# A change to a kernel

A Trainium2 kernel in raw Bass. Each change is traced through the code before it is run; then its result is given, and at the end why.

## The inputs

From the reference program:

~~~python
kernel_name = 'mk_decoder_postln_d1_seqx_r8_180b69'
~~~

The reference program's inputs, by name, type and shape:

~~~text
x: float32 [4, 256, 256]
ctx_2048: float32 [4, 256, 256]
L0_attn_W_K: float32 [16, 128, 256]
L0_attn_W_Q: float32 [16, 128, 256]
L0_attn_W_V: float32 [16, 128, 256]
L0_attn_W_O: float32 [256, 2048]
L0_xattn_q_w: float32 [256, 256]
L0_xattn_q_b: float32 [256]
L0_xattn_k_w: float32 [256, 256]
L0_xattn_k_b: float32 [256]
L0_xattn_v_w: float32 [256, 256]
L0_xattn_v_b: float32 [256]
L0_xattn_k_img_w: float32 [256, 256]
L0_xattn_k_img_b: float32 [256]
L0_xattn_v_img_w: float32 [256, 256]
L0_xattn_v_img_b: float32 [256]
L0_xattn_o_w: float32 [256, 256]
L0_xattn_o_b: float32 [256]
L0_xattn_norm_q_w: float32 [256]
L0_xattn_norm_k_w: float32 [256]
L0_xattn_norm_k_img_w: float32 [256]
L0_ffn_gate_w: float32 [256, 8]
L0_ffn_gate_b: float32 [8]
L0_ffn_w1: float32 [8, 256, 1024]
L0_ffn_b1: float32 [8, 1024]
L0_ffn_w2: float32 [8, 1024, 256]
L0_ffn_b2: float32 [8, 256]
~~~

## The kernel

This version passes the check below. Parts that the changes do not touch are left out, as marked.

~~~python
import concourse.bass as bass
from concourse import mybir
from contextlib import ExitStack
def build_decoder_layer(nc, xT_d, x_d, w_attn_d, ctxT_d, w_x_d, qb_d, kb_d, vb_d, ob_d, nq_d, nk_d,
                        gate_w_d, gate_b_d, w1_d, b1_d, w2_d, b2_d, xs_d, ys_d, out_d):
    f32 = mybir.dt.float32
    f32r = mybir.dt.float32r
    bf16 = mybir.dt.bfloat16
    u32 = mybir.dt.uint32
    i32 = mybir.dt.int32
    ALU = mybir.AluOpType
    ACT = mybir.ActivationFunctionType
    AX = mybir.AxisListType
    P = 128
    D = 256
    DC = D // P
    B = x_d.shape[1] // 2
    TT = x_d.shape[1]
    N = TT * P
    S = N // B
# ... lines 21 to 24 left out
    XH = 16
    XD = D // XH
    ITEMS = XH * B
    E = w1_d.shape[0]
    F = w1_d.shape[3]
    FC = F // P
# ... lines 31 to 39 left out
    CAP = N
    EARLY = 2
    ctx = ExitStack()
    with ctx:
        def sem(name):
            return ctx.enter_context(nc.semaphore(name))
# ... lines 46 to 48 left out
        ident = sb(ctx, "ident", [P, P])
# ... lines 50 to 65 left out
        ctxT = sb(ctx, "ctxT", [P, DC, N])
        w_x = sb(ctx, "w_x", [P, 4, DC, D])
        rows_bc = sb(ctx, "rows_bc", [P, 5, D])
        vb_col = sb(ctx, "vb_col", [P, DC])
        w1 = [sb(ctx, f"w1_{i}", [P, DC, F]) for i in range(2)]
        w2 = [sb(ctx, f"w2_{i}", [P, FC, D]) for i in range(2)]
        b1 = sb(ctx, "b1", [P, E, FC])
        gate_w = sb(ctx, "gate_w", [P, DC, E])
# ... lines 74 to 86 left out
        before = sb(ctx, "before", [P, P], bf16)
# ... lines 88 to 103 left out
        xT_raw = sb(s1, "xT_raw", [P, DC, N])
        xT_hi = sb(s1, "xT_hi", [P, DC, N], f32r)
        xT_lo = sb(s1, "xT_lo", [P, DC, N], f32r)
# ... lines 107 to 127 left out
        XK1 = sb(s2, "XK1", [P, XH // 2, S], f32r)
        xT1 = sb(s2, "xT1", [P, DC, N])
        q_tok = sb(s2, "q_tok", [P, TT, D])
        stack_q = [sb(s2, f"stack_q{i}", [P, XH, 4 * XD], f32r) for i in range(2)]
        QS = [sb(s2, f"QS{i}", [P, XH // 2, S], f32r) for i in range(3)]
        XK2 = sb(s2, "XK2", [P, XH // 2, S], f32r)
        xPT = [sb(s2, f"xPT{i}", [P, 2, S]) for i in range(8)]
        xz = [sb(s2, f"xz{i}", [P, DC, S]) for i in range(2)]
        zt = [sb(s2, f"zt{i}", [P, S]) for i in range(2)]
        z_tok = [sb(s2, f"z_tok{i}", [P, S]) for i in range(2)]
        xnmax = [sb(s2, f"xnmax{i}", [P, 16]) for i in range(2)]
        xnmT = [sb(s2, f"xnmT{i}", [P, P], f32r) for i in range(2)]
# ... lines 140 to 142 left out
        XK0 = sb(s2, "XK0", [P, XH // 2, S], f32r)
# ... lines 144 to 160 left out
        xgT = sb(s3, "xgT", [P, DC, P])
# ... lines 162 to 167 left out
        bank = [ctx.enter_context(nc.psum_tensor(f"bank{i}", [P, 512], f32)) for i in range(8)]
        ps_qk = bank[0:2]
        ps_s = bank[2:4]
        ps_t = bank[4]
        ps_v = bank[5]
# ... lines 173 to 175 left out
        ps_xt = bank[6:8]
        ps_pv = bank[4]
        ps_m = bank[4]
# ... lines 179 to 182 left out
        names = """x_in0 x_in1 acc_in wqk_in0 wqk_in1 wv_in wo_in misc_in
# ... lines 184 to 186 left out
            pv_done zhi_ready zlo_ready o_done o_added chain
            x1_ready xt_done xt_evac
            xk_done xv_done k_ready k_ss v_ready q_done q_ready q_ss
            pool_step krs_ready stats_ready rstd_ready weights_ready ln_stats ln_rstd qrs_ready kst_ready qst_ready stk_done stk_evac_act stk_evac_dve const_ready padded v_ones
            xs_done xmax_ready xm_done xm_evac xm_in xst_done xexp_done xpv_done z_evac zt_done z_ready zb_done xz_evac
            xo_done xbias_ready xo_added
            x2_ready x2t_done x2t_evac g_in g_done sub_ready gexp_done sel_ready rank_done slots_ready cum_ready
            xs_written xgs_in w_in0 w_in1 b2_in xg_in xgt_done xgt_ready h_done h_gelu h_hi_ready h_split w2_hi_ready w2_split y_done y_evac y_stored
            ylo_in yhi_in0 yhi_in1 yhi_in2 yhi_in3 yhi_in4 yhi_in5 yhi_in6 yhi_in7 var_ready root_ready factors_ready out_ready out_written""".split()
        s = {n: sem(n) for n in names}
        block = ctx.enter_context(nc.Block())
        def pairs_loop(eng, body):
            body(0, first_pair=True)
            with eng.Fori(1, PAIRS - 1) as p:
                body(p)
            body(PAIRS - 1, last_pair=True)
        ROUNDS = [(0, TT - 4), (TT - 4, TT - 2), (TT - 2, TT)]
# ... lines 204 to 212 stand in the diff
        def is_last(p):
            return isinstance(p, int) and p == PAIRS - 1
        def head_of(p, st):
            return LAST_ORDER[st] if is_last(p) else (st // B, st % B)
        def o_order(p, st, first_pair):
            if st < 3:
                return [] if first_pair else [(p - 1, 2 + 2 * st), (p - 1, 3 + 2 * st)]
            if is_last(p):
                return [(p, 0), (p, 1)] if st == 5 else [(p, 2), (p, 3)] if st == 6 else []
            return [(p, 0), (p, 1)] if st == 7 else []
        def z_needed(p, t):
            return 8 * p + (3, 4, 7, 8)[t // 2] if is_last(p) else 8 * p + 5 + t // 2
        def stack_parts(u, normed):
            k = u // 2 % 2
            parts = (stack_k, stack_q)[k][u % 2]
            if k == 1:
                hi = parts[:, :, 0:2 * XD].rearrange("p h (a d) -> p h a d", a=2)
# ... lines 230 to 239 left out
        def _(sp):
# ... lines 241 to 257 left out
            for n, row in enumerate((qb_d, kb_d, ob_d, nq_d, nk_d)):
                sp.dma_start(rows_bc[:, n, :], row.partition_broadcast(P)).then_inc(s["misc_in"], 16)
# ... lines 260 to 272 left out
                sp.dma_start(ys_d[bass.ds((p + 1) * N, N), :].rearrange("(a b) d -> a (b d)", a=P),
                             w1[0][:, :, :].rearrange("p c f -> p (c f)")).then_inc(s["slots_zeroed"], 16)
                sp.wait_ge(s["wqk_split"], 2 * p + 4)
                sp.dma_start(w_raw[:, 1, :], w_attn_d[bass.ds(p + 2, 1), :, 1, :]).then_inc(s["wqk_in1"], 16)
            with sp.Fori(0, PAIRS - 2) as p:
                next_parts(p)
            sp.wait_ge(s["wo_split"], PAIRS - 1)
            sp.dma_start(w_raw[:, 3, :], w_attn_d[PAIRS - 1, :, 3, :]).then_inc(s["wo_in"], 16)
            for d, e in [(xs_d, e) for e in range(PAIRS - 2, E)] + [(ys_d, e) for e in range(PAIRS - 1, E)]:
                sp.dma_start(d[e * N:(e + 1) * N, :].rearrange("(a b) d -> a (b d)", a=P),
                             w1[0][:, :, :].rearrange("p c f -> p (c f)")).then_inc(s["slots_zeroed"], 16)
            sp.wait_ge(s["slots_zeroed"], 16 * (2 * E - 1))
            sp.wait_ge(s["y_stored"], 16)
            for e in range(2):
                sp.dma_start(w1[e][:, :, :], w1_d[e]).then_inc(s[f"w_in{e}"], 16)
                sp.dma_start(w2[e][:, :, :], w2_d[e]).then_inc(s[f"w_in{e}"], 16)
            for u in range(ITEMS // UNIT):
# ... lines 290 to 299 stand in the diff
            sp.wait_ge(s["xst_done"], ITEMS)
            sp.wait_ge(s["xs_written"], 16 * 2 * ROUNDS[1][1])
            for e in range(EARLY):
                sp.dma_start(xg_s[:, e, :], xs_d[e * CAP:e * CAP + P, :]).then_inc(s["xgs_in"], 16)
            sp.wait_ge(s["cum_ready"], 1)
            sp.wait_ge(s["xs_written"], 16 * 2 * TT)
            lo = EARLY
            for e in range(E):
                skip = sp.value_load(first_i[0:1, e:e + 1], min_val=0, max_val=N // P - 1) if e < EARLY else 0
                hi = sp.value_load(cum_i[0:1, e:e + 1], min_val=EARLY + 1, max_val=EARLY + 3 * E)
                with sp.Fori(lo, hi) as i:
                    sp.wait_ge(s["xgt_done"], i + 1)
                    row = nc.s_assert_within((i - lo + skip) * P + e * CAP, e * CAP, (e + 1) * CAP - P,
                                             skip_runtime_bounds_check_because="an expert has at most CAP tokens")
                    sp.dma_start(xg[:, :], xs_d[bass.ds(row, P), :]).then_inc(s["xg_in"], 16)
                lo = hi
            sp.wait_ge(s["xgt_done"], lo + 1)
# ... lines 317 to 322 left out
        def _(pool):
# ... lines 324 to 329 left out
            g.memset(ident[:, :], 0.0).then_inc(s["zeroed"], 1)
# ... lines 331 to 333 left out
            g.affine_select(out=ident[:, :], in_=ident[:, :], compare_op=ALU.not_equal, fill=1.0,
                            base=0, pattern=[[-1, P]], channel_multiplier=1).then_inc(s["ident_ready"], 1)
            for at in (0, 256):
                g.affine_select(out=mask[:, at:at + P], in_=mask[:, at:at + P], compare_op=ALU.is_ge,
# ... lines 338 to 445 left out
            pool.wait_ge(s["xt_done"], TT)
            for t in range(TT):
                g.tensor_tensor(acc[:, t, :], acc[:, t, :], rows_bc[:, 2, :], ALU.add).then_inc(s["xbias_ready"], 1)
# ... lines 449 to 469 left out
            for e in range(E):
# ... lines 471 to 476 left out
                        g.indirect_dma_start(y_lo[:, t, :], None, ys_d,
                                             bass.IndirectOffsetOnAxis(ap=slot_i[:, t, 0:1], axis=0))\
                            .then_inc(s["ylo_in"], 16)
                with pool.Fori(lo, hi) as i:
                    pool.wait_ge(s["y_evac"], i + 2)
                    row = nc.s_assert_within((i - lo + skip) * P + e * CAP, e * CAP, (e + 1) * CAP - P,
                                             skip_runtime_bounds_check_because="an expert has at most CAP tokens")
                    g.dma_start(ys_d[bass.ds(row, P), :], ys[:, :]).then_inc(s["y_stored"], 16)
                lo = hi
            pool.wait_ge(s["y_stored"], lo * 16 + 16)
            pool.nop(nofuse=True)
            for t in range(TT):
                g.indirect_dma_start(y_hi[:, t, :], None, ys_d,
                                     bass.IndirectOffsetOnAxis(ap=slot_i[:, t, 1:2], axis=0)).then_inc(s[f"yhi_in{t}"], 16)
        def o_bank(p, t):
            return ps_v if is_last(p) and t in (5, 7) else ps_o
# ... lines 493 to 499 stand in the diff
            batch, m = n // 8, n % 8
            return (6 * batch + (m + 1 if m < 4 else 5 + (m - 4) // 2), 2 * batch + (0 if m < 5 else (m - 3) // 2))
        def on_act(n):
            return n % 8 < 4 or n % 2 == 0
        @block.tensor
        def _(pe):
            mm = nc.tensor.matmul
            def three(out, lh, ll, rh, rl, start, stop):
                mm(out, lh, rh, start=start, stop=False)
                mm(out, lh, rl, start=False, stop=False)
                return mm(out, ll, rh, start=False, stop=stop)
            def qk_unit(p, hh, u, fill=False):
                n = 8 * p + 4 * hh + u
                if u == 0:
                    pe.wait_ge(s["wqk_split"], 2 * p + hh + 1)
                if not (fill and u < 2):
                    pe.wait_ge(s["qk_evac"], n - 1)
                cols = slice(u // 2 * 512, u // 2 * 512 + 512)
                for c in range(DC):
                    a = u % 2 * 256 + c * P
                    last = three(ps_qk[u % 2][:, :], wqk_hi[hh][:, a:a + P], wqk_lo[hh][:, a:a + P],
                                 xT_hi[:, c, cols], xT_lo[:, c, cols], c == 0, c == DC - 1)
                last.then_inc(s["qk_done"], 1)
            def v_unit(p, t, fill=False):
# ... lines 524 to 527 left out
                for c in range(DC):
                    last = three(ps_v[:, 0:D], xT_hi[:, c, t * P:(t + 1) * P], xT_lo[:, c, t * P:(t + 1) * P],
                                 wv_hi[:, c * 256:(c + 1) * 256], wv_lo[:, c * 256:(c + 1) * 256],
                                 c == 0, c == DC - 1)
                last.then_inc(s["v_done"], 1)
            def scores(p, st, first_pair):
# ... lines 534 to 537 left out
                ps, q_, k_ = ps_s[st % 2], QT[hh], KT[hh]
                at = b * S
                mm(ps[:, 0:P], q_[:, at:at + P], k_[:, at:at + P], start=True, stop=True)
                mm(ps[:, P:P + S], q_[:, at + P:at + S], k_[:, at:at + S], start=True, stop=True)\
                    .then_inc(s["s_done"], 1)
            def transposes(i, buf, fill=False):
# ... lines 544 to 546 left out
                for k in range(3):
                    last = nc.tensor.transpose(ps_t[:, k * P:(k + 1) * P], Pr[buf][:, k * P:(k + 1) * P], ident[:, :])
                last.then_inc(s["pt_done"], 1)
            def pv(p, st, fill=False):
# ... lines 551 to 556 left out
                mm(ps_z[:, 0:S], V[:, 2 * b, hh * DH:(hh + 1) * DH], PT[st % 2][:, 0:S], start=True, stop=False)
                mm(ps_z[:, P:S], V[:, 2 * b + 1, hh * DH:(hh + 1) * DH], PT[st % 2][:, S:S + P],
# ... lines 559 to 574 left out
            def xk_unit(t):
# ... lines 576 to 579 left out
                for c in range(DC):
                    last = mm(ps_v[:, 0:D], ctxT[:, c, t * P:(t + 1) * P], w_x[:, 1, c, :],
                              start=c == 0, stop=c == DC - 1)
                last.then_inc(s["xk_done"], 1)
            def xv_unit(t):
# ... lines 585 to 587 left out
                for c in range(DC):
                    last = mm(ps_qk[t % 2][:, 0:D], ctxT[:, c, t * P:(t + 1) * P], w_x[:, 2, c, :],
                              start=c == 0, stop=c == DC - 1)
# ... lines 591 to 630 left out
            pe.wait_ge(s["ident_ready"], 7)
            pairs_loop(pe, attend)
            transposes(STEPS - 1, 1)
            def stack_half(n):
                u, q = n // 2, n % 2
                pe.wait_ge(s[("kst_ready", "qst_ready")[u // 2 % 2]], u // 4 * 2 + u % 2 + 1)
                if n < 2:
                    pe.wait_ge(s["v_ready"], TT)
                else:
                    pe.wait_ge(s["stk_evac_act"], stack_reads(n - 2)[0])
                    if n > 6:
                        pe.wait_ge(s["stk_evac_dve"], stack_reads(n - 2)[1])
                for hp in range(4 * q, 4 * q + 4):
                    last = nc.tensor.transpose(ps_stack[q][:, (hp % 4) * P:(hp % 4 + 1) * P],
                                               (stack_k, stack_q)[u // 2 % 2][u % 2][:, 2 * hp:2 * hp + 2, :]
                                               .rearrange("p a n -> p (a n)").bitcast(f32), ident[:, :])
                last.then_inc(s["stk_done"], 1)
# ... lines 648 to 660 stand in the diff
                    t = 2 * b + j
                    for c in range(DC):
                        last = mm(q_bank(b)[:, j * D:(j + 1) * D], xT1[:, c, t * P:(t + 1) * P], w_x[:, 0, c, :],
                                  start=c == 0, stop=c == DC - 1)
                last.then_inc(s["q_done"], 1)
            def x_scores(i):
                b, h = i // XH, i % XH
                if h == 0:
                    pe.wait_ge(s["stk_evac_act"], stack_reads(8 * b + 7)[0])
                    pe.wait_ge(s["stk_evac_dve"], stack_reads(8 * b + 7)[1])
                if i >= 2:
                    pe.wait_ge(s["xmax_ready"], i - 1)
                elif i == 0:
                    pe.wait_ge(s["xt_evac"], 4)
                for qt in range(2):
                    last = mm(ps_s[i % 2][:, qt * S:(qt + 1) * S], QS[b % 3][head_rows(h), h // 2, qt * P:(qt + 1) * P],
                              XK[b % 3][head_rows(h), h // 2, :], start=True, stop=True)
                last.then_inc(s["xs_done"], 1)
            def m_unit(u):
# ... lines 680 to 690 stand in the diff
                    pe.wait_ge(s["xm_in"], 32 * (j // UNIT + 1))
                if j >= 2:
                    pe.wait_ge(s["xexp_done"], j - 1)
                for kc in range(2):
                    last = mm(ps_xt[j % 2][:, kc * S:(kc + 1) * S], XK[b % 3][head_rows(h), h // 2, kc * P:(kc + 1) * P],
                              QS[b % 3][head_rows(h), h // 2, :], start=True, stop=True)
                last.then_inc(s["xst_done"], 1)
            def x_pv(g):
                b = g // 4
                if g == 0:
                    pe.wait_ge(s["v_ready"], TT)
                    pe.wait_ge(s["q_ready"], 2)
                else:
                    pe.wait_ge(s["z_evac"], g)
                pe.wait_ge(s["xm_evac"], min(ITEMS // UNIT, (GROUP * g + 9) // UNIT + 1))
                pe.wait_ge(s["xexp_done"], GROUP * (g + 1))
                for kc in range(2):
                    for i in range(GROUP):
                        h = g % 4 * GROUP + i
                        last = mm(ps_pv[32 * i:32 * i + 32, 0:S], Vd[b][:, kc, h, :], xPT[h % 8][:, kc, :],
                                  start=kc == 0, stop=kc == 1)
                last.then_inc(s["xpv_done"], 1)
            def z_transposes(g):
                pe.wait_ge(s["z_evac"], g + 1)
                if g == 0:
                    pe.wait_ge(s["q_ready"], B)
                elif g % 2 == 0:
                    pe.wait_ge(s["xz_evac"], g // 2)
                for qt in range(2):
                    at = qt * S + g % 2 * P
                    last = nc.tensor.transpose(ps_zt[:, at:at + P], zt[g % 2][:, qt * P:(qt + 1) * P], ident[:, :])
                last.then_inc(s["zt_done"], 1)
            def z_back(u):
                pe.wait_ge(s["z_ready"], u + 1)
                for qt in range(2):
                    last = nc.tensor.transpose(ps_zt[:, qt * P:(qt + 1) * P], z_tok[u % 2][:, qt * P:(qt + 1) * P],
                                               ident[:, :])
                last.then_inc(s["zb_done"], 1)
            def xo_unit(t):
                b = t // 2
                pe.wait_ge(s["xz_evac"], 2 * b + 2)
                pe.wait_ge(s["stk_evac_act"], stack_reads(8 * B - 1)[0])
                pe.wait_ge(s["stk_evac_dve"], stack_reads(8 * B - 1)[1])
                if b >= 2:
                    pe.wait_ge(s["x2t_evac"], b)
                    pe.wait_ge(s["sel_ready"], 1)
                for c in range(DC):
                    last = mm(ps_stack[t % 2][:, 0:D], xz[b % 2][:, c, (t % 2) * P:(t % 2 + 1) * P], w_x[:, 3, c, :],
                              start=c == 0, stop=c == DC - 1)
                last.then_inc(s["xo_done"], 1)
            def x2t_unit(v):
                pe.wait_ge(s["x2_ready"], 2 * v + 2)
                if v >= 2:
                    pe.wait_ge(s["x2t_evac"], v - 1)
                for t in (2 * v, 2 * v + 1):
                    for c in range(DC):
                        at = (t % 2 * DC + c) * P
                        last = nc.tensor.transpose(ps_stack[v % 2][:, at:at + P], acc[:, t, c * P:(c + 1) * P], ident[:, :])
                last.then_inc(s["x2t_done"], 1)
            def gate_unit(r):
                t0, t1 = ROUNDS[r]
                pe.wait_ge(s["x2t_evac"], t1 // 2)
                pe.wait_ge(s["g_in"], 16 * 3)
                if r >= 1:
                    pe.wait_ge(s["xmax_ready"], ITEMS)
                for t in range(t0, t1):
                    for c in range(DC):
                        last = mm(gate_bank(r)[:, t * E:(t + 1) * E], xT1[:, c, t * P:(t + 1) * P], gate_w[:, c, :],
                                  start=c == 0, stop=c == DC - 1)
                last.then_inc(s["g_done"], 1)
            def rank_unit(r):
                t0, t1 = ROUNDS[r]
                end = t1 + 1 if t1 == TT else t1
                pe.wait_ge(s["sel_ready"], r + 1)
                out = ps_rank[:, 0:(TT + 1) * E].rearrange("p (t e) -> p t e", e=E)
                mm(out[:, t0:end, :], before[:, :], sel[:, t0:end, :],
                   start=True, stop=False)
                for t in range(end - 1):
                    a = max(t + 1, t0)
                    last = mm(out[:, a:end, :], ones_bf[:, :], sel[:, t:t + 1, :].to_broadcast([P, end - a, E]),
                              start=False, stop=t == end - 2)
                last.then_inc(s["rank_done"], 1)
            def xg_transposes(i):
# ... lines 774 to 779 left out
                for c in range(DC):
                    last = nc.tensor.transpose(bank[4][:, c * P:(c + 1) * P], src[:, c * P:(c + 1) * P], ident[:, :])
                last.then_inc(s["xgt_done"], 1)
            def ffn_tile(e, i):
                pe.wait_ge(s[f"w_in{e % 2}"], 32 * (e // 2 + 1))
                pe.wait_ge(s["xgt_ready"], i + 1)
                for f in range(FC):
                    pe.wait_ge(s["h_gelu"], i * FC + f + FC - 3)
                    for c in range(DC):
                        last = mm(ps_h[f % 4][:, 0:P], w1[e % 2][:, c, f * P:(f + 1) * P], xgT[:, c, :],
                                  start=c == 0, stop=c == DC - 1)
# ... lines 791 to 794 left out
                for f in range(FC):
                    if f in H_PARTS:
                        pe.wait_ge(s["h_split"], i * NP + NP + 1 + H_PARTS.index(f))
# ... lines 798 to 803 left out
            o_unit(PAIRS - 1, 4)
            q_unit(0)
            o_unit(PAIRS - 1, 5)
            o_unit(PAIRS - 1, 6)
            o_unit(PAIRS - 1, 7)
            stack_half(0)
            stack_half(1)
            xt_unit(2)
            xt_unit(3)
            for n in range(2, 8):
                stack_half(n)
            for i in range(STEPS_X):
                j = i - LAG
                b, h = i // XH, i % XH
                if 0 <= j < ITEMS:
                    x_scores_t(j)
                if i < ITEMS:
# ... lines 821 to 828 stand in the diff
                    z_transposes((j - 7) // GROUP)
                if i == 1:
                    q_unit(1)
                if i in (9, 10):
                    xt_unit(2 * i - 14)
                    xt_unit(2 * i - 13)
                if i in (12, 14):
                    q_unit((i - 8) // 2)
                if i in XO_AT:
# ... lines 838 to 849 stand in the diff
            gate_unit(2)
            xg_transposes(0)
            rank_unit(2)
            for e in range(EARLY):
                ffn_tile(e, e)
            pe.wait_ge(s["cum_ready"], 1)
            lo = EARLY
            for e in range(E):
                hi = pe.value_load(cum_i[0:1, e:e + 1], min_val=EARLY + 1, max_val=EARLY + 3 * E)
                with pe.Fori(lo, hi) as i:
                    ffn_tile(e, i)
                lo = hi
        @block.scalar
        def _(act):
            A = nc.scalar.activation
            def qk_evac(p, hh, u):
                act.wait_ge(s["qk_done"], 8 * p + 4 * hh + u + 1)
                dst = (QT if u % 2 == 0 else KT)[hh][:, u // 2 * 512:u // 2 * 512 + 512]
                A(dst, ps_qk[u % 2][:, :], ACT.Copy, scale=1.0 if u % 2 == 0 else -SCALE).then_inc(s["qk_evac"], 1)
            def v_evac(p, t):
                act.wait_ge(s["v_done"], TT * p + t + 1)
                A(V[:, t, :], ps_v[:, 0:D], ACT.Copy).then_inc(s["v_evac"], 1)
            def z_high(p, st):
                hh, b = head_of(p, st)
                act.wait_ge(s["pv_done"], 8 * p + st + 1)
                A(z_hi[:, hh, b * S:(b + 1) * S], ps_z[:, 0:S], ACT.Copy).then_inc(s["zhi_ready"], 1)
            def exps(p, st, first_pair):
# ... lines 877 to 880 left out
                A(Pr[buf][:, 0:P], Sm[buf][:, 0:P], ACT.Exp, bias=nmax[buf][:, 0:1], scale=-1.0,
                  accum_out=rsum[buf][:, 0:1])
                A(Pr[buf][:, P:384], Sm[buf][:, P:384], ACT.Exp, bias=nmax[buf][:, 1:2], scale=-1.0,
                  accum_out=rsum[buf][:, 1:2]).then_inc(s["exp_done"], 1)
            def k_squares(t):
# ... lines 886 to 888 left out
                A(junk[:, :], k_tok[:, t, :], ACT.Square, accum_out=kss[:, t:t + 1]).then_inc(s["k_ss"], 1)
            def xv_evac(t):
# ... lines 891 to 893 left out
                A(Vd[t // 2][:, t % 2, :, 0:XD], ps_qk[t % 2][:, 0:D].rearrange("p (h d) -> p h d", h=XH), ACT.Copy)\
# ... lines 895 to 922 left out
            def stack_read(n):
                b, k, j, q = n // 8, n // 4 % 2, n // 2 % 2, n % 2
                cols = slice(j * P, (j + 1) * P)
                if not on_act(n):
                    return
                act.wait_ge(s["stk_done"], n + 1)
                A((XK, QS)[k][b % 3][:, 4 * q:4 * q + 4, cols], ps_stack[q][:, :].rearrange("p (a n) -> p a n", a=4),
                  ACT.Copy).then_inc(s["stk_evac_act"], 1)
            def q_squares(t):
                act.wait_ge(s["q_ready"], t // 2 + 1)
                if t >= 1:
                    act.wait_ge(s["q_ss"], t)
                else:
                    act.wait_ge(s["k_ss"], TT)
                A(junk[:, :], q_tok[:, t, :], ACT.Square, accum_out=qss[:, t:t + 1]).then_inc(s["q_ss"], 1)
            def q_root(a, z):
                act.wait_ge(s["q_ss"], z)
                A(qrs[:, a:z], qss[:, a:z], ACT.Sqrt, scale=1.0 / D / XSCALE ** 2, bias=eps_q[:, 0:1])\
# ... lines 941 to 953 stand in the diff
                    act.wait_ge(s["xpv_done"], (j - 8) // GROUP + 1)
                A(xPT[j % 8][:, :, :], ps_xt[j % 2][:, :].rearrange("p (a n) -> p a n", a=2), ACT.Exp)\
                    .then_inc(s["xexp_done"], 1)
            def z_evac(g):
                act.wait_ge(s["xpv_done"], g + 1)
                if g >= 2:
                    act.wait_ge(s["zt_done"], g - 1)
                A(zt[g % 2][:, :], ps_pv[:, 0:S], ACT.Copy).then_inc(s["z_evac"], 1)
            def xz_evac(u):
                b = u // 2
                act.wait_ge(s["zb_done"], u + 1)
                if b >= 2:
                    act.wait_ge(s["xo_done"], 2 * (b - 1))
                A(xz[b % 2][:, u % 2, :], ps_zt[:, 0:S], ACT.Identity, bias=vb_col[:, u % 2:u % 2 + 1])\
                    .then_inc(s["xz_evac"], 1)
            def x2t_evac(v):
                act.wait_ge(s["x2t_done"], v + 1)
                A(xT1[:, :, 2 * v * P:(2 * v + 2) * P].rearrange("p c (t n) -> p t c n", t=2),
                  ps_stack[v % 2][:, :].rearrange("p (t c n) -> p t c n", t=2, c=DC), ACT.Copy).then_inc(s["x2t_evac"], 1)
            def w2_high(e, a=0, z=FC):
                act.wait_ge(s[f"w_in{e % 2}"], 32 * (e // 2 + 1))
                for f in range(a, z, 2):
                    last = A(w2_hi[e % 2][:, f:f + 2, :], w2[e % 2][:, f:f + 2, :], ACT.Copy)
                if z == FC:
                    last.then_inc(s["w2_hi_ready"], 1)
            def gate_exp():
                act.wait_ge(s["sub_ready"], 1)
                A(probs[:, :, :], probs[:, :, :], ACT.Exp).then_inc(s["gexp_done"], 1)
            def norm_root(count, a, z):
                act.wait_ge(s["var_ready"], count)
                A(rstd[:, a:z], mv[:, a:z, 1], ACT.Sqrt, bias=eps_ln[:, 0:1]).then_inc(s["root_ready"], 1)
            xt_evac(0)
            xt_evac(1)
            z_high(PAIRS - 1, 7)
            norm_root(1, 2, 4)
            act.wait_ge(s["k_ss"], TT)
            A(krs[:, 4:TT], kss[:, 4:TT], ACT.Sqrt, scale=1.0 / D, bias=eps_rms[:, 0:1]).then_inc(s["root_ready"], 1)
            act.wait_ge(s["misc_in"], 16 * 8)
            q_squares(0)
            q_squares(1)
            q_root(0, 2)
            for n in range(2):
                stack_read(n)
            xt_evac(2)
            xt_evac(3)
            for n in range(2, 8):
                stack_read(n)
# ... lines 1001 to 1008 stand in the diff
                    x_exps(j)
                if i >= UNIT and i % UNIT == 1 and i <= ITEMS + 1:
                    m_evac(i // UNIT - 1)
                if i == 3:
                    q_squares(2)
                    q_squares(3)
                    q_root(2, 4)
                if i == 7:
# ... lines 1017 to 1034 stand in the diff
            gate_exp()
            act.wait_ge(s["g_in"], 16 * 3)
            def gelus(e, i):
                for f in range(FC):
                    act.wait_ge(s["h_done"], i * FC + f + 1)
                    if f in H_PARTS:
                        act.wait_ge(s["h_split"], i * NP + 1 + H_PARTS.index(f))
                    A(hT[:, f, :], ps_h[f % 4][:, 0:P], ACT.Gelu_apprx_tanh, bias=b1[:, e, f:f + 1])\
                        .then_inc(s["h_gelu"], 1)
            for e in range(EARLY):
                gelus(e, e)
            act.wait_ge(s["cum_ready"], 1)
            lo = EARLY
            for e in range(E):
                hi = act.value_load(cum_i[0:1, e:e + 1], min_val=EARLY + 1, max_val=EARLY + 3 * E)
                if 1 <= e < E - 1:
                    act.wait_ge(s["y_done"], lo + 1)
# ... lines 1052 to 1056 left out
                if EARLY <= e + 1 < E:
                    w2_high(e + 1)
                lo = hi
            for g in range(TT // 2):
                norm_root(4 + g, 2 * g, 2 * g + 2)
                act.wait_ge(s["factors_ready"], g + 1)
                for t in (2 * g, 2 * g + 1):
                    A(acc[:, t, :], acc[:, t, :], ACT.Identity, scale=rstd[:, t:t + 1], bias=shift[:, t:t + 1])\
                        .then_inc(s["out_ready"], 1)
        @block.vector
        def _(dve):
# ... lines 1068 to 1076 left out
            def split_x(half):
                cols = slice(half * 512, (half + 1) * 512)
                dve.wait_ge(s[f"x_in{half}"], 16)
                for c in range(DC):
# ... lines 1081 to 1086 left out
            def mask_max(p, st, first_pair):
# ... lines 1088 to 1092 left out
                for a, z in ((0, P), (P, 384)):
                    last = v.tensor_tensor_reduce(out=Sm[buf][:, a:z], in0=ps_s[buf][:, a:z], in1=mask[:, a:z],
# ... lines 1095 to 1108 left out
            def z_low(p, st):
                hh, b = head_of(p, st)
                dve.wait_ge(s["zhi_ready"], 8 * p + st + 1)
                cols = slice(b * S, (b + 1) * S)
                v.tensor_tensor(z_lo[:, hh, cols], ps_z[:, 0:S], z_hi[:, hh, cols].bitcast(f32), ALU.subtract)\
# ... lines 1114 to 1121 left out
            def k_add(t):
# ... lines 1123 to 1125 left out
                v.tensor_tensor(k_tok[:, t, :], ps_v[:, 0:D], rows_bc[:, 1, :], ALU.add).then_inc(s["k_ready"], 1)
# ... lines 1127 to 1181 left out
            def stack_read(n):
                b, k, j, q = n // 8, n // 4 % 2, n // 2 % 2, n % 2
                cols = slice(j * P, (j + 1) * P)
                if on_act(n):
                    return
                dve.wait_ge(s["stk_done"], n + 1)
                v.tensor_copy(QS[b % 3][:, 4 * q:4 * q + 4, cols],
                              ps_stack[q][:, :].rearrange("p (a n) -> p a n", a=4)).then_inc(s["stk_evac_dve"], 1)
            def row_stats(t):
                chained(v.bn_stats(stats[:, t, :], acc[:, t, :]))
                return v.bn_aggr(mv[:, t, :], stats[:, t, :])
            def norm_apply(t, ready):
                v.tensor_scalar(acc[:, t, :], acc[:, t, :], mv[:, t, 0:1], rstd[:, t:t + 1],
                                ALU.subtract, ALU.mult).then_inc(ready, 1)
            def q_add(b):
                dve.wait_ge(s["q_done"], b + 1)
                v.tensor_tensor(q_tok[:, 2 * b:2 * b + 2, :], q_bank(b)[:, :].rearrange("p (t d) -> p t d", t=2),
                                rows_bc[:, 0, :].unsqueeze(1).to_broadcast([P, 2, D]), ALU.add).then_inc(s["q_ready"], 1)
            def x_max(i):
                h, u = i % UNIT, i // UNIT
# ... lines 1202 to 1208 stand in the diff
                dve.wait_ge(s["zt_done"], 2 * u + 2)
                if u >= 2:
                    dve.wait_ge(s["zb_done"], u - 1)
                z = ps_zt[:, :].rearrange("p (n d) -> p n d", d=2 * XD)
                chained(v.reciprocal(z_rinv[:, :], z[:, :, XD]))
                v.tensor_tensor(z_tok[u % 2][:, :].rearrange("p (n d) -> p n d", d=XD), z[:, :, 0:XD],
                                z_rinv[:, :].unsqueeze(2).to_broadcast([P, 16, XD]), ALU.mult).then_inc(s["z_ready"], 1)
            def xo_add(t, stats_sem="chain"):
                dve.wait_ge(s["xo_done"], t + 1)
                dve.wait_ge(s["xbias_ready"], TT)
                v.tensor_tensor(acc[:, t, :], acc[:, t, :], ps_stack[t % 2][:, 0:D], ALU.add).then_inc(s["xo_added"], 1)
                dve.wait_ge(s["xo_added"], t + 1)
                if stats_sem == "chain":
                    chained(row_stats(t))
                else:
                    row_stats(t).then_inc(s[stats_sem], 1)
            def over_experts(a, t0, t1):
# ... lines 1226 to 1240 left out
            def gate_select(r):
                t0, t1 = ROUNDS[r]
                n = t1 - t0
                chained(v.tensor_copy(top_f[:, t0:t1, :], top_i[:, t0:t1, 0:2]))
                for k, oneh in enumerate((first, second)):
                    last = v.tensor_tensor(oneh[:, t0:t1, :], iota_e[:, :].unsqueeze(1).to_broadcast([P, n, E]),
                                           over_experts(top_f[:, t0:t1, k], t0, t1), ALU.is_equal)
                chained(last)
                v.tensor_tensor(sel[:, t0:t1, :], first[:, t0:t1, :], second[:, t0:t1, :], ALU.add)\
                    .then_inc(s["sel_ready"], 1)
# ... lines 1251 to 1292 left out
            def xgt_evac(count_done):
                dve.wait_ge(s["xgt_done"], count_done)
                v.tensor_copy(xgT[:, :, :], bank[4][:, 0:D].rearrange("p (c n) -> p c n", c=DC))\
# ... lines 1296 to 1335 left out
            z_low(PAIRS - 1, 6)
            rows_stats(2, 4, "var_ready")
            z_low(PAIRS - 1, 7)
            o_add(PAIRS - 1, 4)
            chained(inverse(rstd[:, 2:4], 1))
            norm_apply(2, s["x1_ready"])
            norm_apply(3, s["x1_ready"])
            q_add(0)
            o_add(PAIRS - 1, 5)
            inverse(krs[:, 4:TT], 2).then_inc(s["krs_ready"], 1)
            o_add(PAIRS - 1, 6)
            chained(inverse(qrs[:, 0:2], 3))
            stack_make(2)
            stack_make(3)
            o_add(PAIRS - 1, 7)
            for n in range(4, 8):
                stack_read(n)
# ... lines 1353 to 1360 stand in the diff
                    q_add(1)
                if i == 4:
                    inverse(qrs[:, 2:4], 4).then_inc(s["qrs_ready"], 1)
                if i in (1, 3):
                    row_stats((i + 7) // 2).then_inc(s["ln_stats"], 1)
                if i in (5, 6):
                    row_stats(i + 1).then_inc(s["var_ready"] if i == 6 else s["ln_stats"], 1)
                if i == 8:
                    chained(inverse(rstd[:, 4:TT], 5))
                if i in (8, 9):
                    norm_apply(2 * i - 12, s["x1_ready"])
                    norm_apply(2 * i - 11, s["x1_ready"])
                if i in (13, 15):
                    q_add((i - 9) // 2)
                if b + 1 < B and h - 1 in STACK_AT[b + 1]:
# ... lines 1376 to 1404 stand in the diff
            chained(inverse(rstd[:, TT - 2:TT], 6))
            norm_apply(TT - 2, s["x2_ready"])
            norm_apply(TT - 1, s["x2_ready"])
            w2_low(0)
            gate_logits(2)
            gate_shift()
            gate_index(2)
            gate_select(2)
            xgt_evac(2)
            slots(2)
            count_tiles()
            gate_weights()
            dve.wait_ge(s["b2_in"], 16)
            for e in range(EARLY):
                h_splits(e)
                xgt_evac(e + 3)
                if e == 0:
# ... lines 1422 to 1466 left out
    P = 128
# ... lines 1468 to 1511 left out
~~~

## The check

Each version is built for the chip and then run in the instruction-level simulator with its race detector on. The run must end, and the outputs must be finite and agree with the reference within bounds. A version can fail by a data race, a semaphore race, a deadlock, NaN or inf, wrong values, a read of memory that it has not written, or a refusal by the build. The simulator fills memory that was never written with NaN and refuses most reads of bytes that still belong to an earlier tile. The race detector takes semaphore waits and drains, with what follows from them, as order. Queue order serves between TensorE's matmuls and transposes, except in the row-tile case below; on another engine it does not order a compute instruction's write after an earlier compute instruction's read, whatever the distance. It also counts as data races, when nothing orders them, two engines on one PSUM bank and 32-partition quadrant, reads included; two matmuls from different row tiles of one tiling mode into one bank and quadrant; and two Pool instructions in which different Q7 cores both read or both write the same 16 partitions, the cores being counted from each operand's start partition. A wait on an engine's compute instruction covers its earlier compute instructions. Most reads of SBUF or PSUM bytes last written under another tensor's name are refused, padding included.

## Change 1, to the kernel above

~~~diff
--- before.py
+++ after.py
@@ -204,9 +204,10 @@
         H_PARTS = (0, 3, 6)
         NP = len(H_PARTS)
         STACK_AT = ((), (7, 8, 9, 10, 11, 12, 13, 14), (0, 1, 3, 5, 7, 9, 11, 13), (0, 1, 3, 5, 7, 9, 11, 13))
-        XO_AT = (47, 48, 52, 53, 68, 69, 85, 86)
-        LAG = 13
-        UNIT = 8
+        XO_AT = (47, 48, 49, 50, 64, 65, 81, 82)
+        LAG = 9
+        UNIT = 4
+        ZUNIT = 8
         GROUP = 4
         STEPS_X = XO_AT[-2]
         LAST_ORDER = ((0, 0), (0, 1), (1, 0), (1, 1), (0, 2), (0, 3), (1, 2), (1, 3))
@@ -290,10 +291,10 @@
                 sp.wait_ge(s["xm_evac"], u + 1)
                 for e in range(2):
                     at = e * 4 * XD + 3 * XD
-                    row = QS[u // 2 % 3][at:at + 1, u % 2 * 4:u % 2 * 4 + 4, :].rearrange("p a (q n) -> p (a q) n", q=2)
-                    sp.dma_start(row.bitcast(f32), xnmT[u % 2][e * 8:e * 8 + 8, :].bitcast(f32))\
+                    row = QS[u // 4 % 3][at:at + 1, u % 4 * 2:u % 4 * 2 + 2, :].rearrange("p a (q n) -> p (a q) n", q=2)
+                    sp.dma_start(row.bitcast(f32), xnmT[u % 2][e * 4:e * 4 + 4, :].bitcast(f32))\
                         .then_inc(s["xm_in"], 16)
-                if u == 5:
+                if u == 11:
                     sp.wait_ge(s["xst_done"], 2 * XH)
                     sp.dma_start(b2[:, :, :], b2_d.rearrange("e d -> (e d)").partition_broadcast(P)
                                  .rearrange("p (e d) -> p e d", e=E)).then_inc(s["b2_in"], 16)
@@ -493,7 +494,7 @@
         def gate_bank(r):
             return ps_stack[0] if r == 0 else ps_gate
         def xt_bank(t):
-            return (ps_s if t < 4 else ps_xt)[t % 2]
+            return ps_s[t % 2][:, 0:D] if t < 4 else ps_v[:, t % 2 * D:t % 2 * D + D]
         def q_bank(b):
             return ps_t if b < 2 else ps_v
         def stack_reads(n):
@@ -648,13 +649,13 @@
             def xt_unit(t):
                 pe.wait_ge(s["x1_ready"], t + 1)
                 if t % 4 >= 2:
-                    pe.wait_ge(s["xt_evac"], t - 1)
+                    pe.wait_ge(s["xt_evac"], t - 1 if t < 4 else 6)
                 for c in range(DC):
                     last = nc.tensor.transpose(xt_bank(t)[:, c * P:(c + 1) * P], acc[:, t, c * P:(c + 1) * P],
                                                ident[:, :])
                 last.then_inc(s["xt_done"], 1)
             def q_unit(b):
-                pe.wait_ge(s["xt_evac"], 2 * b + 2)
+                pe.wait_ge(s["xt_evac"], 2 * b + 2 if b < 2 else TT)
                 if b % 2 == 1:
                     pe.wait_ge(s["q_ready"], b)
                 for j in range(2):
@@ -680,11 +681,11 @@
                 pe.wait_ge(s["xmax_ready"], UNIT * u + UNIT)
                 if u >= 1:
                     pe.wait_ge(s["xm_evac"], u)
-                    if u >= 2:
-                        pe.wait_ge(s["z_evac"], 2 * u - 2)
+                    if u >= 3:
+                        pe.wait_ge(s["z_evac"], u - 2)
                 else:
                     pe.wait_ge(s["q_ready"], 2)
-                nc.tensor.transpose(ps_m[0:16, S:S + P], xnmax[u % 2][:, :], ident[:, :]).then_inc(s["xm_done"], 1)
+                nc.tensor.transpose(ps_m[0:8, S:S + P], xnmax[u % 2][:, 0:8], ident[:, :]).then_inc(s["xm_done"], 1)
             def x_scores_t(j):
                 b, h = j // XH, j % XH
                 if j % UNIT == 0:
@@ -821,8 +822,8 @@
                     x_scores(i)
                 if i >= UNIT and i % UNIT == 1 and i <= ITEMS + 1:
                     m_unit(i // UNIT - 1)
-                if j >= 13 and (j - 13) % UNIT == 0 and j - 13 < ITEMS:
-                    z_back((j - 13) // UNIT)
+                if j >= 13 and (j - 13) % ZUNIT == 0 and j - 13 < ITEMS:
+                    z_back((j - 13) // ZUNIT)
                 if j >= 5 and (j - 5) % GROUP == 0 and j - 5 < ITEMS:
                     x_pv((j - 5) // GROUP)
                 if j >= 7 and (j - 7) % GROUP == 0 and j - 7 < ITEMS:
@@ -838,12 +839,12 @@
                     xo_unit(XO_AT.index(i))
                 if b + 1 < B and h in STACK_AT[b + 1]:
                     stack_half(8 * (b + 1) + STACK_AT[b + 1].index(h))
-                if i in (57, 61, 73):
-                    x2t_unit((57, 61, 73).index(i))
-                if i in (63, 75):
-                    gate_unit((63, 75).index(i))
-                if i in (66, 78):
-                    rank_unit((66, 78).index(i))
+                if i in (55, 59, 69):
+                    x2t_unit((55, 59, 69).index(i))
+                if i in (61, 71):
+                    gate_unit((61, 71).index(i))
+                if i in (64, 74):
+                    rank_unit((64, 74).index(i))
             xo_unit(TT - 2)
             xo_unit(TT - 1)
             x2t_unit(TT // 2 - 1)
@@ -941,13 +942,17 @@
                     .then_inc(s["root_ready"], 1)
             def xt_evac(t):
                 act.wait_ge(s["xt_done"], t + 1)
-                A(xT1[:, :, t * P:(t + 1) * P], xt_bank(t)[:, 0:D].rearrange("p (c n) -> p c n", c=DC),
+                A(xT1[:, :, t * P:(t + 1) * P], xt_bank(t).rearrange("p (c n) -> p c n", c=DC),
                   ACT.Copy).then_inc(s["xt_evac"], 1)
+            def xt_evac_two(t):
+                act.wait_ge(s["xt_done"], t + 2)
+                A(xT1[:, :, t * P:(t + 2) * P].rearrange("p c (t n) -> p t c n", t=2),
+                  ps_v[:, :].rearrange("p (t c n) -> p t c n", t=2, c=DC), ACT.Copy).then_inc(s["xt_evac"], 2)
             def m_evac(u):
                 act.wait_ge(s["xm_done"], u + 1)
                 if u >= 2:
                     act.wait_ge(s["xm_in"], 32 * (u - 1))
-                A(xnmT[u % 2][0:16, :], ps_m[0:16, S:S + P], ACT.Copy).then_inc(s["xm_evac"], 1)
+                A(xnmT[u % 2][0:8, :], ps_m[0:8, S:S + P], ACT.Copy).then_inc(s["xm_evac"], 1)
             def x_exps(j):
                 act.wait_ge(s["xst_done"], j + 1)
                 if j >= 8:
@@ -1001,8 +1006,8 @@
             for i in range(STEPS_X):
                 j = i - LAG
                 b, h = i // XH, i % XH
-                if j >= 14 and (j - 14) % UNIT == 0 and j - 14 < ITEMS:
-                    xz_evac((j - 14) // UNIT)
+                if j >= 14 and (j - 14) % ZUNIT == 0 and j - 14 < ITEMS:
+                    xz_evac((j - 14) // ZUNIT)
                 if j >= 6 and (j - 6) % GROUP == 0 and j - 6 < ITEMS:
                     z_evac((j - 6) // GROUP)
                 if 0 <= j < ITEMS:
@@ -1017,18 +1022,17 @@
                     norm_root(2, 4, TT)
                     A(warm[:, :], eps_rms[:, :], ACT.Exp)
                 if i in (9, 10):
-                    xt_evac(2 * i - 14)
-                    xt_evac(2 * i - 13)
+                    xt_evac_two(2 * i - 14)
                 if i in (14, 16):
                     q_squares(i - 10)
                     q_squares(i - 9)
                 if b + 1 < B and h - 1 in STACK_AT[b + 1]:
                     stack_read(8 * (b + 1) + STACK_AT[b + 1].index(h - 1))
-                if i in (58, 62, 74):
-                    x2t_evac((58, 62, 74).index(i))
-                if i in (79, 83):
-                    w2_high(0, (i - 79), (i - 79) + 4)
-                if i == 83:
+                if i in (56, 60, 70):
+                    x2t_evac((56, 60, 70).index(i))
+                if i in (75, 79):
+                    w2_high(0, (i - 75), (i - 75) + 4)
+                if i == 79:
                     w2_high(1)
             norm_root(3, TT - 2, TT)
             x2t_evac(TT // 2 - 1)
@@ -1202,7 +1206,7 @@
                 dve.wait_ge(s["xs_done"], i + 1)
                 if h == 0 and u >= 2:
                     dve.wait_ge(s["xm_done"], u - 1)
-                at = h % 2 * 8 + h // 2 * 2
+                at = h % 2 * 4 + h // 2 * 2
                 v.tensor_reduce(xnmax[u % 2][:, at:at + 2], ps_s[i % 2][:, :].rearrange("p (a n) -> p a n", a=2), AX.X,
                                 ALU.max, negate=True).then_inc(s["xmax_ready"], 1)
             def z_normalise(u):
@@ -1353,8 +1357,8 @@
             for i in range(STEPS_X):
                 j = i - LAG
                 b, h = i // XH, i % XH
-                if j >= 12 and (j - 12) % UNIT == 0 and j - 12 < ITEMS:
-                    z_normalise((j - 12) // UNIT)
+                if j >= 12 and (j - 12) % ZUNIT == 0 and j - 12 < ITEMS:
+                    z_normalise((j - 12) // ZUNIT)
                 if i < ITEMS:
                     x_max(i)
                 if i == 2:
@@ -1376,29 +1380,29 @@
                     stack_read(8 * (b + 1) + STACK_AT[b + 1].index(h - 1))
                 if i - 1 in XO_AT:
                     xo_add(XO_AT.index(i - 1))
-                if i in (49, 54):
+                if i in (49, 51):
                     dve.sem_inc(s["stats_ready"], 1)
-                if i in (55, 56, 59, 60):
-                    tile = (55, 56, 59, 60).index(i)
+                if i in (53, 54, 57, 58):
+                    tile = (53, 54, 57, 58).index(i)
                     dve.wait_ge(s["rstd_ready"], tile // 2 + 1)
                     norm_apply(tile, s["x2_ready"])
-                if i == 64:
+                if i == 62:
                     gate_logits(0)
                     gate_index(0)
+                if i == 63:
+                    gate_select(0)
                 if i == 65:
-                    gate_select(0)
-                if i == 67:
                     slots(0)
-                if i == 70:
+                if i == 66:
                     root_two(4)
-                if i == 72:
+                if i == 68:
                     norm_apply(4, s["x2_ready"])
                     norm_apply(5, s["x2_ready"])
-                if i == 76:
+                if i == 72:
                     gate_logits(1)
                     gate_index(1)
                     gate_select(1)
-                if i == 79:
+                if i == 75:
                     slots(1)
             xo_add(TT - 2)
             xo_add(TT - 1, stats_sem="var_ready")
~~~

### Trace

1. The hunks in order.
 - Constants: XO_AT becomes (47,48,49,50,64,65,81,82), LAG 9, UNIT 4, new ZUNIT 8; STEPS_X becomes 81.
 - sp: the `xnmT` to `QS` row DMA uses u//4 and four partitions per e; the b2 load moves to u==11.
 - `xt_bank`: t>=4 moves to halves of ps_v (bank 5).
 - `xt_unit`/`q_unit`: thresholds on xt_evac.
 - `m_unit`: z_evac threshold, transpose of 8 columns into ps_m[0:8].
 - PE loop: z_back by ZUNIT; x2t, gate and rank steps move.
 - ACT: `xt_evac_two` (+2), m_evac of 8 rows, xz_evac by ZUNIT, x2t_evac and w2_high steps.
 - DVE: x_max column, z_normalise by ZUNIT, later steps move.

2. Max packing. With UNIT 4, `at = h % 2 * 4 + h // 2 * 2`: h=0,1,2,3 gives 0,4,2,6, two columns each, so columns 0:8 are filled. The transpose reads `xnmax[u % 2][:, 0:8]`, all written. Row e*4+2*hp+qt holds parity e, pair hp, half qt. The DMA writes pairs `u % 4 * 2` onward in QS[u//4%3], q=2: u=0 gives pairs 0,1 of batch 0, u=7 pairs 6,7 of batch 1, u=15 pairs 6,7 of QS[0] for batch 3. Shapes and order agree. Reuse of xnmax is held by xm_done u-1, of xnmT by xm_in 32*(u-1).

3. Does bank 4 stay ordered between m_unit and x_pv? m_unit(u) runs at i=4u+5; x_pv(g) at j=4g+5, i=4g+14. Earlier x_pv are g<=u-3, and `pe.wait_ge(s["z_evac"], u - 2)` covers g=u-3. In the other direction x_pv(g) waits xm_evac min(16, g+3), and the last m_unit issued before it is u=g+2. For g=0 that is 3 units; for g=15 it is 16. q_unit(1) in bank 4 is covered by q_ready 2. Both directions hold.

4. Does the lag starve x_scores_t? x_scores_t(0) at i=9 needs xm_in 32, from m_unit(0) at i=5. x_scores_t(40) at i=49 needs xm_in 352, unit 10, issued at i=45. x_scores_t(60) at i=69 needs unit 15, issued at i=65. Each precedes its wait on PE, and ACT issues m_evac in the same iteration as the m_unit. No cycle.

5. Bank 5 and the xt tiles. xt_unit(4) at i=9 has no xt_evac wait, but x1_ready 5 comes from norm_apply(4), DVE i=8, after o_add(PAIRS-1, 7), the last attention read of ps_v there. xt_unit(6) at i=10 waits xt_evac 6, met by xt_evac 0..3 plus the +2 of xt_evac_two(4). q_unit(2) waits 8; q_unit(3) waits q_ready 3. Each half is [P, 256], and the evacuation view t,c,n matches. Closed.

6. The z chain. z_normalise(u) at j=8u+12 follows z_transposes(2u+1) at j=8u+11, z_back at 8u+13, xz_evac at 8u+14. For u=7, xz_evac is at j=70, i=79, below 81. For u=3 the steps are i=45, 46, 47.

7. XO placement: xo_unit(t) writes ps_stack[t % 2][:, 0:D]; for t = 0 to 3 xo_add(t) on DVE reads it at i = XO_AT[t]+1, after x_max(i). Question: what holds xo_unit(2), now at i=49, behind the read by xo_add(0), now at DVE i=48? The waits in xo_unit(2), b=1, are `xz_evac` 4 and the two stk_evac totals; the x2t_evac and sel_ready waits apply only for b >= 2. There is no wait on xo_added.

8. Indirect order is then needed. Before the change xo_unit(2) stood at i=52, and x_scores(52) waits `xmax_ready` 51, met by x_max(50), later on DVE than xo_add(0) at i=48. xo_unit(3) at 53 needed x_max(51), later than xo_add(1) at i=49. So the spacing carried the order.

9. After the change x_scores(49) waits xmax_ready 48, met by x_max(47) at DVE i=47. xo_add(0) is at DVE i=48, after x_max(48), so it is not covered. The other PE waits up to there: m_unit(11) at i=49 waits xmax_ready 48 as well, xm_evac 11 and z_evac 9; x_scores_t(40) waits xm_in 352 and xexp_done 39, resting on older maxima; at j=40 no x_pv, z_transposes or z_back fires. xz_evac 4 rests on z_normalise(3), DVE i=45. The stk_evac totals end with the stack read at i=46 (b=2, h-1=13). None reaches xo_add(0).

10. The same for xo_unit(3) at i=50, against xo_add(1) at DVE i=49: x_scores(50) needs xmax_ready 49, x_max(48), earlier than both adds. x_pv(9) there needs z_evac 9 and xm_evac 12, resting on xmax 48. So xo_unit(3) may overwrite ps_stack[1] while DVE still reads it.

11. The accesses are a TensorE write and a VectorE read of the same bytes, all quadrants. The Trainium skill's page on PSUM states that a TensorE write together with a VectorE access to one bank and quadrant is a collision, with semaphores as the guard. No semaphore path exists here.

12. Later places: xo_unit(4) at 64 waits xz_evac 6 (i=63), x2t_evac 2 (i=60) and sel_ready 1 (DVE i=63), all earlier. x2t_unit(0) at 55 waits x2_ready 2, after xo_add(2) and xo_add(3) at DVE i=50 and 51. These hold.

13. Weighing: no deadlock or shape fault emerges. The unordered pair at i=49 against xo_add(0), and at i=50 against xo_add(1), exists on every schedule for a detector that follows waits. Wrong numbers would only be its consequence. The forecast is a data race on ps_stack.

Verdict before the run: it fails with a data race (chance of passing: 5 in 100).

### Result

The version failed with a data race.

~~~text
PsumBankConflict: PSUM bank conflict (core 0): DVE READ(bank0) and the earlier PE WRITE(bank0) both use PSUM bank 0, partitions 0-31, and nothing orders them: the earlier instruction is PE instruction #2090 and engine DVE is only synchronized with PE instructions through #2079.
Prior Instruction I-3051 :  PE Matmult out=[dt.float32@bank0_set:[[512, 128], [1, 256]]] in=[dt.float32@w_x_set+1792:[[2048, 128], [1, 256]], dt.float32@xz1_set+256:[[512, 128], [1, 128]]] start_tensor_calc=False stop_tensor_calc=True tile_size=(128, 128) tile_position=(0, 0)  update:S[xo_done]++1
Current Instruction I-6470 : DVE TensorTensor wait:S[xbias_ready]>=8 out=[dt.float32@acc_set:[[2048, 128], [1, 256]]] in=[dt.float32@acc_set:[[2048, 128], [1, 256]], dt.float32@bank0_set:[[512, 128], [1, 256]]] op=AluOpType.add  update:S[xo_added]++1
~~~

## Trying a fix

Steps 7 to 9 found it. I-3051 reads xz1_set+256, which is chunk 1 of an even tile of an odd batch: xo_unit(2), PE #2090, writing bank 0. I-6470 is the bank 0 read of xo_add(0); DVE has followed PE only through #2079. Step 10 has the twin, xo_unit(3).

~~~diff
--- before.py
+++ after.py
@@ -731,4 +731,6 @@
                 b = t // 2
                 pe.wait_ge(s["xz_evac"], 2 * b + 2)
+                if t >= 2:
+                    pe.wait_ge(s["xo_added"], t - 1)
                 pe.wait_ge(s["stk_evac_act"], stack_reads(8 * B - 1)[0])
                 pe.wait_ge(s["stk_evac_dve"], stack_reads(8 * B - 1)[1])
~~~

xo_unit(t) now waits for xo_add(t - 2), the last add on its bank, so tiles 2 and 3 are both ordered. No cycle arises: xo_add(0) at DVE step 48 and xo_add(1) at step 49 need scores and tiles that PE issued earlier, and `xbias_ready` 8 from Pool, whose bias adds wait for `xt_done` 8, reached by PE's step 10. DVE waits for each xo_added count before the next, so the counts stay ordered. The remaining risk is a hidden fault at the moved gate and rank steps, whose banks are partly left out. Chance of passing: 86 in 100.

The patched version passed the check.

The run confirms that waiting on `xo_added` orders both reused banks, and no second fault shows; the patched version was not run on a chip. The patch cures the fault. For tiles 4 to 7 the new wait adds no order, since `x2t_evac` already reaches past those adds. It gives up only letting `xo_unit(2)` and `xo_unit(3)` start before the adds two tiles back have finished. The forecast's remark on gate and rank banks rested partly on left-out lines.

## Why change 1 failed

The deciding rule is one engine at a time per PSUM bank and quadrant, as the check and the Trainium skill's page on PSUM have it. In the passing kernel the spacing protected these lines: `x_scores(52)` waited for `x_max(50)`, which DVE runs after `xo_add(0)`. By that page overlap on a chip raises `PSUM_COLLISION`, and an earlier write would also destroy the first product; not run there.

The trace in hindsight. Steps 7 to 9 decided the case, and their recount holds. Step 10's second pair stands in the failing code though the message does not name it; the patched version orders it too. The pass also supports, in the simulator, steps 2 to 6 and 12 on packing, bank 4, bank 5 and the later places. Step 5's last read of `ps_v` by `o_add` rested on left-out lines.

To carry over. When a step table is compressed, recompute for each PSUM bank reuse which wait reaches the previous reader; here a score wait two steps behind the loop index had ordered it only through the old spacing.
